# A change to a kernel

A Trainium2 kernel in Tile. Each change is traced through the code before it is run; then its result is given, and at the end why.

## The inputs

From the reference program:

~~~python
kernel_name = 'mk_sandwich_d1_jaxref_r4_75e187'
~~~

The reference program's inputs, by name, type and shape:

~~~text
L0_attn_hidden_states: float32 [8, 512, 1024]
L0_attn_Wq: float32 [1024, 1024]
L0_attn_Wk: float32 [1024, 1024]
L0_attn_Wv: float32 [1024, 1024]
L0_attn_Wo: float32 [1024, 1024]
L0_ffn_weight: float32 [1024, 1024]
L0_ffn_bias: float32 [1024]
L0_ffn_lora_A: float32 [3, 16, 1024]
L0_ffn_lora_B: float32 [3, 1024, 16]
L0_ffn_lora_start_indices: int32 [4]
~~~

## The kernel

This version passes the check below.

~~~python
from collections import defaultdict
from contextlib import ExitStack
import concourse.bass as bass
import concourse.tile as tile
from concourse import mybir
from concourse.bass import ts
from concourse.masks import make_identity
from concourse._compat import with_exitstack
F32 = mybir.dt.float32
I32 = mybir.dt.int32
AF = mybir.ActivationFunctionType
ALU = mybir.AluOpType
PSUM = bass.MemoryType.PSUM
DRAM = bass.MemoryType.DRAM
P = 128
B, S, E = 8, 512, 1024
HEADS, HD = 16, 64
NT = S // P
NK = E // P
NH = NK // 2
HT = S // 2
NQUAD = HEADS // 4
HALF = 512
NLORA, RANK = 3, 16
NR = NLORA * RANK
EPS = 1e-5
MASK_VAL = -1e9
PRODUCTS = [
    ("L11", "R11", "a"),
    ("S2", "T2", "b"),
    ("S1", "T1", "c"),
    ("S3", "T3", "b"),
    ("L12", "R21", "a"),
    ("L22", "T4", "d"),
    ("S4", "R22", "c"),
]
NP = len(PRODUCTS)
class Product:
    def __init__(self, nc, pool, tmp, shape, name, mm, dest, extra=None):
        self.nc, self.pool, self.tmp, self.shape, self.name = nc, pool, tmp, shape, name
        self.mm, self.dest, self.extra = mm, dest, extra or {}
        self.acc, self.t = {}, {}
    def product(self, n):
        left, right, a = PRODUCTS[n]
        first = a not in self.acc
        if first:
            self.acc[a] = self.pool.tile(self.shape, F32, tag="acc", name=f"acc{a}_{self.name}")
        self.mm(self.acc[a], left, right, first, self.extra.get(n))
    def _tmp(self, n):
        self.t[n] = self.tmp.tile(self.shape, F32, tag=n, name=f"{n}_{self.name}")
        return self.t[n]
    def drain(self, n):
        nc, t, acc = self.nc, self.t, self.acc
        add = lambda out, x, a: nc.vector.tensor_tensor(out, acc[a], x, op=ALU.add)
        if n == 1:
            nc.scalar.copy(self._tmp("p1"), acc["a"])
        elif n == 2:
            add(self._tmp("u2"), t["p1"], "b")
        elif n == 4:
            add(self._tmp("u3"), t["p1"], "b")
            add(self.dest(1, 1), t["u3"], "c")
        elif n == 5:
            nc.scalar.copy(self.dest(0, 0), acc["a"])
        elif n == 6:
            add(self.dest(1, 0), t["u3"], "d")
        elif n == 7:
            add(self.dest(0, 1), t["u2"], "c")
@with_exitstack
def sandwich_kernel(
    ctx: ExitStack,
    tc: tile.TileContext,
    x: bass.AP,
    wq: bass.AP,
    wk: bass.AP,
    wv: bass.AP,
    wo: bass.AP,
    wf: bass.AP,
    lora_a: bass.AP,
    lora_b: bass.AP,
    bias: bass.AP,
    starts: bass.AP,
    rope: bass.AP,
    lora_idx: bass.AP,
    out: bass.AP,
):
    nc = tc.nc
    ctx.enter_context(tc.manual_schedule())
    const = ctx.enter_context(tc.tile_pool(name="const", bufs=1))
    dram = ctx.enter_context(tc.tile_pool(name="dram", bufs=1, space=DRAM))
    ident = const.tile([P, P], F32, name="ident")
    make_identity(nc, ident)
    eps = const.tile([P, 1], F32, name="eps")
    nc.gpsimd.memset(eps, EPS)
    eps_sd = const.tile([P, 1], F32, name="eps_sd")
    def moments(pool, src, mv, name):
        st = pool.tile([P, 2, 6], F32, tag="bnst", name=f"bnst_{name}")
        for g in range(2):
            nc.vector.bn_stats(st[:, g, :], src[:, ts(g, HALF)])
        nc.vector.bn_aggr(mv, st)
    def rstd_of(pool, var, n, name):
        sd = pool.tile([P, n], F32, tag="sd", name=f"sd_{name}")
        nc.scalar.activation(sd, var, AF.Sqrt, bias=eps, scale=1.0)
        rs = pool.tile([P, n], F32, tag="rstd", name=f"rstd_{name}")
        nc.vector.reciprocal(rs, sd)
        return rs
    def normed(dst, src, mean, rs):
        nc.vector.tensor_scalar(dst, src, mean, rs, op0=ALU.subtract, op1=ALU.mult)
    def left_sums(L, s1, s2, s4):
        L11, L12, L21, L22 = (L[f"L{n}"] for n in ("11", "12", "21", "22"))
        L.update(S1=s1, S2=s2, S3=L21, S4=s4)
        return [
            lambda eng: eng.tensor_tensor(s1, L21, L22, op=ALU.add),
            lambda eng: eng.tensor_tensor(s2, s1, L11, op=ALU.subtract),
            lambda eng: eng.tensor_tensor(L21, L11, L21, op=ALU.subtract),
            lambda eng: eng.tensor_tensor(s4, L12, s2, op=ALU.subtract),
        ]
    def right_sums(eng, R, t1, t2, t3, t4):
        eng.tensor_tensor(t1, R["R12"], R["R11"], op=ALU.subtract)
        eng.tensor_tensor(t2, R["R22"], t1, op=ALU.subtract)
        eng.tensor_tensor(t3, R["R22"], R["R12"], op=ALU.subtract)
        eng.tensor_tensor(t4, R["R21"], t2, op=ALU.subtract)
        R.update(T1=t1, T2=t2, T3=t3, T4=t4)
    attn = [dram.tile([P, NK, S], F32, name=f"attn_{b}") for b in range(B)]
    phase_a = ExitStack()
    streams = ExitStack()
    qkvp = phase_a.enter_context(tc.tile_pool(name="qkv", bufs=2))
    work = phase_a.enter_context(tc.tile_pool(name="work", bufs=2))
    small = phase_a.enter_context(tc.tile_pool(name="small", bufs=4))
    ac = phase_a.enter_context(tc.tile_pool(name="ac", bufs=1))
    ps_p = phase_a.enter_context(tc.tile_pool(name="ps_p", bufs=3, space=PSUM))
    ps_s = phase_a.enter_context(tc.tile_pool(name="ps_s", bufs=1, space=PSUM))
    ps_t = phase_a.enter_context(tc.tile_pool(name="ps_t", bufs=2, space=PSUM))
    ps_v = phase_a.enter_context(tc.tile_pool(name="ps_v", bufs=1, space=PSUM))
    xp = streams.enter_context(tc.tile_pool(name="xp", bufs=4, side="right"))
    xtp = streams.enter_context(tc.tile_pool(name="xtp", bufs=2, side="right"))
    wp = streams.enter_context(tc.tile_pool(name="wp", bufs=2, side="right"))
    xs, rs_x, mv_x = {}, {}, {}
    def load_x(b, t):
        xs[b, t] = xp.tile([P, E], F32, tag="x", name=f"x_{b}_{t}")
        nc.sync.dma_start(out=xs[b, t], in_=x[b, ts(t, P), :])
    def stats_x(b, t):
        if t % 2 == 0:
            mv_x[b, t // 2] = small.tile([P, 2, 2], F32, tag="mv", name=f"mv_{b}_{t}")
        moments(small, xs[b, t], mv_x[b, t // 2][:, t % 2, :], f"{b}_{t}")
    def rstd_x(b, h):
        rs_x[b, h] = rstd_of(small, mv_x[b, h][:, :, 1], 2, f"x{b}_{h}")
    def norm_x(b, t):
        h, c = divmod(t, 2)
        normed(xs[b, t], xs[b, t], mv_x[b, h][:, c, 0:1], rs_x[b, h][:, c : c + 1])
    xr = {}
    def open_xt(b):
        xr[b] = {
            n: xtp.tile([P, NH, HT], F32, tag=n, name=f"{n}_{b}")
            for n in ("R11", "R12", "R21", "R22", "T1", "T2", "T4")
        }
    def transpose_x(b, t, g):
        pt = ps_t.tile([P, NH, P], F32, tag="tp", name=f"ptx_{b}_{t}_{g}")
        for k in range(NH):
            nc.tensor.transpose(pt[:, k, :], xs[b, t][:, ts(NH * g + k, P)], ident)
        return pt
    def keep_xt(b, t, g, pt):
        j, c = divmod(t, 2)
        nc.scalar.copy(xr[b][f"R{g + 1}{j + 1}"][:, :, ts(c, P)], pt)
    def sums_x(b, eng):
        R = xr[b]
        right_sums(eng, R, R["T1"], R["T2"], R["R12"], R["T4"])
    def prepare_x(b):
        ev = defaultdict(list)
        for t in range(NT):
            ev[t].append(lambda t=t: load_x(b, t))
        ev[8].append(lambda: open_xt(b))
        for t in range(NT):
            ev[6 + 2 * t + (t // 2) * 6].append(lambda t=t: stats_x(b, t))
        for h in range(2):
            ev[10 + 10 * h].append(lambda h=h: rstd_x(b, h))
            for c in range(2):
                ev[12 + 10 * h + c].append(lambda h=h, c=c: norm_x(b, 2 * h + c))
        at = [21, 22, 23, 30, 31, 32, 42, 43]
        for n in range(8):
            t, g = divmod(n, 2)
            ev[at[n]].append(("pe", lambda t=t, g=g: transpose_x(b, t, g)))
            ev[at[n]].append(("post", lambda pt, t=t, g=g: keep_xt(b, t, g, pt)))
        ev[46].append(lambda: sums_x(b, nc.gpsimd))
        return ev
    cos = ac.tile([P, S], F32, name="cos")
    sin = ac.tile([P, S], F32, name="sin")
    mask = ac.tile([P, S], F32, name="mask")
    w_in = {"q": wq, "k": wk, "v": wv}
    ws = {}
    def slab_of(n):
        u, w = divmod(n, 3)
        return u, "qkv"[w]
    N_SLABS = 3 * B * NQUAD
    def load_w(n):
        if n >= N_SLABS:
            return
        u, w = slab_of(n)
        raw = wp.tile([P, 2, 2, NH, P], F32, tag="raw", bufs=3, name=f"w{w}_{u}")
        nc.sync.dma_start(out=raw, in_=w_in[w][u % NQUAD])
        ws[n] = {f"L{i + 1}{j + 1}": raw[:, i, j] for i in range(2) for j in range(2)}
    def sums_w(n, eng):
        if n >= N_SLABS:
            return
        u, w = slab_of(n)
        c = wp.tile([P, 3, NH, P], F32, tag="sums", name=f"s{w}_{u}")
        for op in left_sums(ws[n], c[:, 0], c[:, 1], c[:, 2]):
            op(eng)
    heads = {}
    def open_heads(u):
        heads[u] = {
            "q": qkvp.tile([P, 2, S], F32, tag="q", name=f"q_{u}"),
            "k": qkvp.tile([P, 2, S], F32, tag="k", name=f"k_{u}"),
            "v": qkvp.tile([P, NT, 2 * P], F32, tag="v", name=f"v_{u}"),
        }
    def slab(n):
        u, w = slab_of(n)
        R, L = xr[u // NQUAD], ws[n]
        name = f"{w}{u}"
        if w == "v":
            def mm(acc, left, right, first, _):
                for c in range(2):
                    for k in range(NH):
                        nc.tensor.matmul(
                            acc[:, ts(c, P)],
                            lhsT=R[right][:, k, ts(c, P)],
                            rhs=L[left][:, k, :],
                            start=(first and c == 0 and k == 0),
                            stop=True,
                            skip_group_check=True,
                        )
            def dest(i, j):
                return heads[u]["v"][:, 2 * j : 2 * j + 2, ts(i, P)]
            return Product(nc, ps_p, work, [P, HT], name, mm, dest), None
        eo = [work.tile([P, S], F32, tag="eo"[i] + "w", name=f"{'eo'[i]}{name}") for i in range(2)]
        def mm(acc, left, right, first, _):
            for k in range(NH):
                nc.tensor.matmul(
                    acc,
                    lhsT=L[left][:, k, :],
                    rhs=R[right][:, k, :],
                    start=(first and k == 0),
                    stop=True,
                    skip_group_check=True,
                )
        return Product(nc, ps_p, work, [P, HT], name, mm, lambda i, j: eo[i][:, ts(j, HT)]), eo
    def rotate(n, eo, step, m):
        u, w = slab_of(n)
        e, o = eo
        if step == 0:
            for i in range(4):
                m[i] = work.tile([P, S], F32, tag=f"m{i}", bufs=1, name=f"m{i}{w}_{u}")
            nc.vector.tensor_tensor(m[0], e, cos, op=ALU.mult)
            nc.vector.tensor_tensor(m[1], o, sin, op=ALU.mult)
            nc.gpsimd.tensor_tensor(m[0], m[0], m[1], op=ALU.add)
        elif step == 1:
            nc.vector.tensor_tensor(m[2], o, cos, op=ALU.mult)
            nc.vector.tensor_tensor(m[3], e, sin, op=ALU.mult)
            nc.gpsimd.tensor_tensor(m[2], m[2], m[3], op=ALU.add)
        else:
            for c in range(2):
                for h in range(4):
                    r = (h % 2) * HD + c * 32
                    nc.sync.dma_start(
                        out=heads[u][w][r : r + 32, h // 2, :],
                        in_=m[2 * c][h * 32 : (h + 1) * 32, :],
                    )
    class Pair:
        def __init__(self, u, i):
            self.u, self.i = u, i
            self.name = f"{u}_{i}"
            self.pr, self.sm, self.ps = {}, {}, {}
        def scores(self, qbs):
            qT, kT = heads[self.u]["q"], heads[self.u]["k"]
            ps = ps_s.tile([P, 2, S], F32, tag="s", name=f"s_{self.name}_{qbs[0]}")
            at = 0
            for qb in qbs:
                L = (qb + 1) * P
                for j in range(2):
                    r = slice(j * HD, (j + 1) * HD)
                    nc.tensor.matmul(
                        ps[:, j, at : at + L],
                        lhsT=qT[r, self.i, ts(qb, P)],
                        rhs=kT[r, self.i, :L],
                        start=True,
                        stop=True,
                    )
                self.ps[qb] = ps[:, :, at : at + L]
                at += L
        def exps(self, qbs):
            pr = work.tile([P, 2, S], F32, tag="pr", bufs=4, name=f"pr_{self.name}_{qbs[0]}")
            at = 0
            for qb in qbs:
                L = (qb + 1) * P
                v = self.pr[qb] = pr[:, :, at : at + L]
                at += L
                nm = small.tile([P, 2], F32, tag="nm", name=f"nm_{self.name}_{qb}")
                sm = self.sm[qb] = small.tile([P, 2], F32, tag="sm", name=f"sm_{self.name}_{qb}")
                for j in range(2):
                    nc.vector.tensor_tensor_reduce(
                        out=v[:, j, :],
                        in0=self.ps[qb][:, j, :],
                        in1=mask[:, S - L :],
                        scale=-1.0 / HD**0.5,
                        scalar=3.0e38,
                        op0=ALU.add,
                        op1=ALU.min,
                        accum_out=nm[:, j : j + 1],
                    )
                    nc.scalar.activation(
                        v[:, j, :], v[:, j, :], AF.Exp,
                        bias=nm[:, j : j + 1], scale=-1.0, accum_out=sm[:, j : j + 1],
                    )
        def scale(self, qbs):
            for qb in qbs:
                rs = small.tile([P, 2], F32, tag="rs", name=f"rs_{self.name}_{qb}")
                nc.vector.reciprocal(rs, self.sm[qb])
                for j in range(2):
                    v = self.pr[qb][:, j, :]
                    nc.scalar.mul(v, v, rs[:, j : j + 1])
        def transpose(self, qbs):
            if qbs[0] == 0:
                self.pT = [
                    work.tile([P, NT, S], F32, tag="pT", name=f"pT_{self.name}_{j}")
                    for j in range(2)
                ]
            self.pt = []
            for j in range(2):
                pt = ps_t.tile([P, NT, P], F32, tag="tp", name=f"ptp_{self.name}_{qbs[0]}_{j}")
                n = 0
                for qb in qbs:
                    for kb in range(qb + 1):
                        nc.tensor.transpose(pt[:, n, :], self.pr[qb][:, j, ts(kb, P)], ident)
                        n += 1
                self.pt.append(pt)
        def keep(self, qbs):
            for j in range(2):
                copy = nc.scalar.copy if j == 0 else nc.vector.tensor_copy
                if qbs[0] == 0:
                    copy(self.pT[j][:, 0, 0 : 2 * P], self.pt[j][:, 0:2, :])
                    copy(self.pT[j][:, 1, P : 2 * P], self.pt[j][:, 2, :])
                else:
                    (qb,) = qbs
                    copy(self.pT[j][:, : qb + 1, ts(qb, P)], self.pt[j][:, : qb + 1, :])
        def values(self):
            v = heads[self.u]["v"]
            self.po = po = ps_v.tile([P, S], F32, tag="v", name=f"po_{self.name}")
            for kb in range(NT):
                for j in range(2):
                    c = (2 * self.i + j) * HD
                    nc.tensor.matmul(
                        po[j * HD : (j + 1) * HD, kb * P :],
                        lhsT=v[:, kb, c : c + HD],
                        rhs=self.pT[j][:, kb, kb * P :],
                        start=(kb == 0),
                        stop=(kb == NT - 1),
                    )
        def store(self):
            b, quad = divmod(self.u, NQUAD)
            ao = work.tile([P, S], F32, tag="ao", name=f"ao_{self.name}")
            nc.vector.tensor_copy(ao, self.po)
            nc.sync.dma_start(out=attn[b][:, 2 * quad + self.i, :], in_=ao)
        def events(self):
            A, B2, C = (0, 1), (2,), (3,)
            return {
                0: [("pe", lambda: self.scores(A)), ("post", lambda _: self.exps(A))],
                2: [("pe", lambda: self.scores(B2)), ("post", lambda _: self.exps(B2))],
                3: [lambda: self.scale(A)],
                4: [
                    ("pe", lambda: self.transpose(A)), ("post", lambda _: self.keep(A)),
                    ("pe", lambda: self.scores(C)), ("post", lambda _: self.exps(C)),
                ],
                5: [lambda: self.scale(B2)],
                6: [("pe", lambda: self.transpose(B2)), ("post", lambda _: self.keep(B2))],
                7: [lambda: self.scale(C)],
                8: [("pe", lambda: self.transpose(C)), ("post", lambda _: self.keep(C))],
                10: [("pe", self.values), ("post", lambda _: self.store())],
            }
    U = B * NQUAD
    events = defaultdict(list)
    PER = 3 * NP
    def run(tick, filler):
        evs = events.pop(tick, [])
        got = []
        for e in evs:
            if isinstance(e, tuple) and e[0] == "pe":
                got.append(e[1]())
        if filler:
            filler()
        got = iter(got)
        for e in evs:
            if not isinstance(e, tuple):
                e()
            elif e[0] == "post":
                e[1](next(got))
    def add(at, evs):
        for k, v in evs.items():
            events[at + k] += v
    pending = []
    def unit_filler(u, base):
        fill = {}
        for w in range(3):
            n = 3 * u + w
            cell = {}
            def go(p, n=n, w=w, cell=cell):
                if p == 0:
                    if w == 0:
                        open_heads(u)
                    cell["s"], cell["eo"] = slab(n)
                    load_w(n + 2)
                cell["s"].product(p)
                if p == 0:
                    while pending:
                        pending.pop()()
                if p:
                    cell["s"].drain(p)
                if p == 1:
                    sums_w(n + 1, nc.gpsimd)
                if p == NP - 1:
                    pending.append(lambda: cell["s"].drain(NP))
                    if cell["eo"] is not None:
                        m = {}
                        for k in range(3):
                            events[base + w * NP + NP + 1 + k].append(
                                lambda k=k: rotate(n, cell["eo"], k, m)
                            )
            for p in range(NP):
                fill[w * NP + p] = lambda p=p, go=go: go(p)
        return fill
    nc.scalar.activation(eps_sd, eps, AF.Sqrt)
    for t in range(NT):
        load_x(0, t)
        if t == 1:
            load_w(0)
    load_w(1)
    nc.sync.dma_start(out=cos, in_=rope[0])
    nc.sync.dma_start(out=sin, in_=rope[1])
    nc.gpsimd.memset(mask, 0.0)
    nc.gpsimd.affine_select(
        out=mask[:, S - P :], in_=mask[:, S - P :], compare_op=ALU.is_ge, fill=MASK_VAL,
        base=0, pattern=[[-1, P]], channel_multiplier=1,
    )
    sums_w(0, nc.gpsimd)
    open_xt(0)
    for t in range(NT):
        mv = small.tile([P, 2], F32, tag="mv0", name=f"mv0_{t}")
        moments(small, xs[0, t], mv, f"0_{t}")
        rs = rstd_of(small, mv[:, 1:2], 1, f"x0_{t}")
        normed(xs[0, t], xs[0, t], mv[:, 0:1], rs)
        for g in range(2):
            keep_xt(0, t, g, transpose_x(0, t, g))
    sums_x(0, nc.vector)
    fill = unit_filler(0, -PER)
    for k in range(PER):
        run(k - PER, fill[k])
    NS = 2 * B
    aT = {}
    def blocks(s):
        b, t = divmod(s, 2)
        return b, (t, t + 2)
    def load_slab(s):
        b, tt = blocks(s)
        aT[s] = ap.tile([P, NK, 2, P], F32, tag="aT", bufs=2, name=f"aT_{s}")
        for j in range(2):
            nc.sync.dma_start(out=aT[s][:, :, j, :], in_=attn[b][:, :, ts(tt[j], P)])
    def sums(pool, t, tag, name, eng):
        R = {f"R{g + 1}{j + 1}": t[:, ts(g, NH), j, :] for g in range(2) for j in range(2)}
        c = pool.tile([P, 4, NH, P], F32, tag=tag, name=f"{tag}_{name}")
        right_sums(eng, R, c[:, 0], c[:, 1], c[:, 2], c[:, 3])
        return R
    for u in range(U):
        base = u * PER
        b, quad = divmod(u, NQUAD)
        add(base, Pair(u, 0).events())
        add(base + 10, Pair(u, 1).events())
        if quad == 0 and b + 1 < B:
            add(base, prepare_x(b + 1))
        if u + 1 < U:
            fill = unit_filler(u + 1, base)
            for k in range(PER):
                run(base + k, fill[k])
        else:
            while pending:
                pending.pop()()
            streams.close()
            wop = tc.alloc_tile_pool(name="wo", bufs=1, side="right")
            ap = tc.alloc_tile_pool(name="ap", bufs=1, side="right")
            def load_halves(pool, src, name):
                W = {}
                for n in ("L11", "L21", "L22", "L12"):
                    W[n] = pool.tile([P, NH, HALF], F32, name=f"{name}_{n}")
                    nc.sync.dma_start(out=W[n], in_=src[int(n[1]) - 1, int(n[2]) - 1])
                s = [pool.tile([P, NH, HALF], F32, name=f"{name}_{n}") for n in ("S1", "S2", "S4")]
                return W, left_sums(W, *s)
            Wo, wo_sums = load_halves(wop, wo, "wo")
            load_slab(0)
            aR = {0: sums(ap, aT[0], "aS", 0, nc.gpsimd)}
            for op in wo_sums:
                op(nc.gpsimd)
            for k in range(PER + 1):
                run(base + k, None)
    assert not events, sorted(events)
    phase_a.close()
    with ExitStack() as a:
        wfp = a.enter_context(tc.tile_pool(name="wf", bufs=1))
        lc = a.enter_context(tc.tile_pool(name="lc", bufs=1))
        big = a.enter_context(tc.tile_pool(name="big", bufs=1))
        rows = a.enter_context(tc.tile_pool(name="rows", bufs=2))
        small = a.enter_context(tc.tile_pool(name="small2", bufs=6))
        tmp = a.enter_context(tc.tile_pool(name="tmp2", bufs=1))
        ps_p = a.enter_context(tc.tile_pool(name="ps_p2", bufs=4, space=PSUM))
        ps_t = a.enter_context(tc.tile_pool(name="ps_t2", bufs=2, space=PSUM))
        ps_h = a.enter_context(tc.tile_pool(name="ps_h", bufs=1, space=PSUM))
        xin, xT, o = {}, {}, {}
        def load_xin(s):
            b, tt = blocks(s)
            for j in range(2):
                xin[s, j] = rows.tile([P, E], F32, tag="xr", name=f"xr_{s}_{j}")
                nc.sync.dma_start(out=xin[s, j], in_=x[b, ts(tt[j], P), :])
        Wf, wf_sums = load_halves(wfp, wf, "wf")
        load_xin(0)
        la_sb = lc.tile([P, NK, HD], F32, name="la_sb")
        nc.gpsimd.memset(la_sb, 0.0)
        nc.sync.dma_start(out=la_sb[:, :, 0:NR], in_=lora_a.rearrange("(k p) r -> p k r", p=P))
        lb_sb = lc.tile([P, E], F32, name="lb_sb")
        nc.gpsimd.memset(lb_sb, 0.0)
        nc.sync.dma_start(out=lb_sb[0:NR, :], in_=lora_b)
        nc.sync.dma_start(out=lb_sb[HD : HD + NR, :], in_=lora_b)
        nc.sync.dma_start(out=lb_sb[NR : NR + 1, :], in_=bias)
        lbd = lc.tile([P, HALF], F32, name="lbd")
        nc.gpsimd.tensor_tensor(lbd, lb_sb[:, 0:HALF], lb_sb[:, HALF:E], op=ALU.subtract)
        idx_sb = lc.tile([P, B + 2], F32, name="idx_sb")
        nc.sync.dma_start(out=idx_sb, in_=lora_idx)
        st_i = lc.tile([P, 4], I32, name="st_i")
        nc.sync.dma_start(out=st_i, in_=starts.to_broadcast([P, 4]))
        st_f = lc.tile([P, 4], F32, name="st_f")
        nc.vector.tensor_copy(st_f, st_i)
        le = lc.tile([P, 4, B], F32, name="le")
        for n in range(4):
            nc.vector.tensor_scalar(
                le[:, n, :], idx_sb[:, 2:], st_f[:, n : n + 1], None, op0=ALU.is_ge
            )
        sel = lc.tile([P, B], F32, name="sel")
        low = lc.tile([P, B], F32, name="low")
        nc.vector.tensor_scalar(low, le[:, 0, :], -1.0, 2.0, op0=ALU.mult, op1=ALU.add)
        nc.vector.tensor_tensor(low, low, le[:, 1, :], op=ALU.mult)
        nc.vector.tensor_tensor(low, low, le[:, 0, :], op=ALU.add)
        nc.vector.tensor_scalar(sel, le[:, 3, :], 3.0, None, op0=ALU.add)
        nc.vector.tensor_tensor(sel, sel, low, op=ALU.subtract)
        nc.vector.tensor_tensor(sel, sel, le[:, 2, :], op=ALU.mult)
        nc.vector.tensor_tensor(sel, sel, low, op=ALU.add)
        nc.vector.tensor_scalar(sel, sel, idx_sb[:, 0:1], None, op0=ALU.is_equal)
        hts = {}
        def attn_out(s):
            o[s] = [rows.tile([P, E], F32, tag="o", bufs=4, name=f"o_{s}_{j}") for j in range(2)]
            def mm(acc, left, right, first, _):
                for k in range(NH):
                    nc.tensor.matmul(
                        acc, lhsT=aR[s][right][:, k, :], rhs=Wo[left][:, k, :],
                        start=(first and k == 0), stop=True, skip_group_check=True,
                    )
            dest = lambda i, j: o[s][j][:, ts(i, HALF)]
            return Product(nc, ps_p, tmp, [P, HALF], f"o{s}", mm, dest)
        ys = {}
        def feed_forward(s):
            ys[s] = [rows.tile([P, E], F32, tag="y", name=f"y_{s}_{j}") for j in range(2)]
            R, ht = xT[s], hts[s]
            lora = {
                2: (1, lb_sb[:, HALF:E]), 4: (0, lb_sb[:, 0:HALF]),
                5: (0, lb_sb[:, HALF:E]), 6: (1, lbd),
            }
            def mm(acc, left, right, first, extra):
                for k in range(NH):
                    nc.tensor.matmul(
                        acc, lhsT=R[right][:, k, :], rhs=Wf[left][:, k, :],
                        start=(first and k == 0), stop=True, skip_group_check=True,
                    )
                if extra:
                    j, rhs = extra
                    nc.tensor.matmul(
                        acc, lhsT=ht[:, ts(j, P)], rhs=rhs,
                        start=False, stop=True, skip_group_check=True,
                    )
            dest = lambda i, j: ys[s][j][:, ts(i, HALF)]
            return Product(nc, ps_p, tmp, [P, HALF], f"f{s}", mm, dest, lora)
        st = {}
        def stats(key, src, h, j, mv):
            if (key, j) not in st:
                st[key, j] = small.tile([P, 2, 6], F32, tag="bnst", name=f"bn_{key}_{j}")
            nc.vector.bn_stats(st[key, j][:, h, :], src[:, ts(h, HALF)])
        def rstd(key):
            mv = small.tile([P, 2, 2], F32, tag="mv", name=f"mv_{key}")
            for j in range(2):
                nc.vector.bn_aggr(mv[:, j, :], st.pop((key, j)))
            return mv, rstd_of(small, mv[:, :, 1], 2, key)
        xn = {}
        def ln_o(s):
            for j in range(2):
                for h in range(2):
                    stats(f"o{s}", o[s][j], h, j, None)
            mv, rs = rstd(f"o{s}")
            for j in range(2):
                normed(o[s][j], o[s][j], mv[:, j, 0:1], rs[:, j : j + 1])
                nc.gpsimd.tensor_tensor(o[s][j], o[s][j], xin[s, j], op=ALU.add)
        def ln_x(s):
            for j in range(2):
                for h in range(2):
                    stats(f"x{s}", o[s][j], h, j, None)
            mv, rs = rstd(f"x{s}")
            for j in range(2):
                xn[s, j] = rows.tile([P, E], F32, tag="xn", name=f"xn_{s}_{j}")
                normed(xn[s, j], o[s][j], mv[:, j, 0:1], rs[:, j : j + 1])
        x1t = {}
        def transpose_x1(s, j, g):
            if (s not in x1t):
                x1t[s] = big.tile([P, NK, 2, P], F32, tag="xT", name=f"xT_{s}")
            pt = ps_t.tile([P, NH, P], F32, tag="tp", name=f"ptf_{s}_{j}_{g}")
            for k in range(NH):
                nc.tensor.transpose(pt[:, k, :], xn[s, j][:, ts(NH * g + k, P)], ident)
            return pt
        def keep_x1(s, j, g, pt):
            nc.scalar.copy(x1t[s][:, ts(g, NH), j, :], pt)
        def lora_in(s):
            ph = ps_h.tile([P, 2 * P], F32, tag="h", name=f"ph_{s}")
            for k in range(NK):
                r = (k % 2) * HD
                nc.tensor.matmul(
                    ph[r : r + HD, :], lhsT=la_sb[:, k, :], rhs=x1t[s][:, k, :, :],
                    start=(k < 2), stop=(k >= NK - 2),
                )
            return ph
        def lora_keep(s, ph):
            b = s // 2
            hts[s] = lc.tile([P, 2 * P], F32, tag="ht", bufs=2, name=f"ht_{s}")
            nc.vector.tensor_scalar(
                hts[s], ph, sel[:, b : b + 1], idx_sb[:, 1:2], op0=ALU.mult, op1=ALU.add
            )
        def finish(s, j):
            b, tt = blocks(s)
            y = ys[s][j]
            mv = small.tile([P, 2], F32, tag="mvy", name=f"mvy_{s}_{j}")
            moments(small, y, mv, f"y{s}_{j}")
            rs = rstd_of(small, mv[:, 1:2], 1, f"y{s}_{j}")
            last = s == NS - 1 and j == 1
            for h in range(2 if last else 1):
                c = ts(h, HALF) if last else slice(0, E)
                normed(y[:, c], y[:, c], mv[:, 0:1], rs)
                eng = nc.vector if h else nc.gpsimd
                eng.tensor_tensor(y[:, c], y[:, c], o[s][j][:, c], op=ALU.add)
                nc.sync.dma_start(out=out[b, ts(tt[j], P), c], in_=y[:, c])
        for n, op in enumerate(wf_sums):
            events[4 + n].append(lambda op=op: op(nc.vector))
        order = [("o", 0)]
        for s in range(NS):
            if s + 1 < NS:
                order.append(("o", s + 1))
            order.append(("f", s))
        pending = []
        for g, (kind, s) in enumerate(order):
            base = g * NP
            if kind == "o":
                events[base + NP].append(lambda s=s: ln_o(s))
                events[base + NP + 2].append(lambda s=s: ln_x(s))
                at = base + NP + 4 if s == 0 else base + 2 * NP + (0 if s + 1 < NS else 0)
                for n in range(4):
                    j, gg = divmod(n, 2)
                    events[at + n // 2].append(("pe", lambda s=s, j=j, gg=gg: transpose_x1(s, j, gg)))
                    events[at + n // 2].append(("post", lambda pt, s=s, j=j, gg=gg: keep_x1(s, j, gg, pt)))
                events[at + 2].append(("pe", lambda s=s: lora_in(s)))
                events[at + 2].append(("post", lambda ph, s=s: lora_keep(s, ph)))
                events[at + 2].append(
                    lambda s=s: xT.__setitem__(s, sums(big, x1t[s], "xS", s, nc.gpsimd))
                )
                if s + 1 < NS:
                    events[base].append(lambda s=s: load_slab(s + 1))
                    events[base + 3].append(lambda s=s: load_xin(s + 1) if s == 0 else None)
                    if s:
                        events[base + NP + 3].append(lambda s=s: load_xin(s + 1))
                    nxt = base + NP + (0 if s == 0 else 3)
                    events[nxt - 1].append(
                        lambda s=s: aR.__setitem__(s + 1, sums(ap, aT[s + 1], "aS", s + 1, nc.gpsimd))
                    )
            else:
                events[base + NP - 1].append(lambda s=s: finish(s, 0))
                events[base + NP].append(lambda s=s: finish(s, 1))
        for g, (kind, s) in enumerate(order):
            base = g * NP
            cell = {}
            for p in range(NP):
                def fill(p=p):
                    if p == 0:
                        cell["p"] = attn_out(s) if kind == "o" else feed_forward(s)
                    cell["p"].product(p)
                    if p == 0:
                        while pending:
                            pending.pop()()
                    else:
                        cell["p"].drain(p)
                    if p == NP - 1:
                        c = cell["p"]
                        pending.append(lambda: c.drain(NP))
                if kind == "f" and s == NS - 1 and p == 0:
                    while pending:
                        pending.pop()()
                    for k in sorted(k for k in events if k < base + 3):
                        run(k, None)
                run(base + p, fill)
        while pending:
            pending.pop()()
        for k in sorted(events):
            run(k, None)
    ap.release()
    wop.release()
_OUTS = [((B, S, E), "float32")]
def _shape_constants():
    import numpy as np
    inv_freq = np.float32(1.0) / np.power(
        np.float32(10000.0), np.arange(0, HD, 2, dtype=np.float32) / np.float32(HD)
    )
    ang = np.arange(S, dtype=np.float32)[:, None] * inv_freq[None, :]
    rope = np.stack([np.tile(np.cos(ang).T, (4, 1)), np.tile(np.sin(ang).T, (4, 1))])
    idx = np.zeros((P, B + 2), np.float32)
    idx[:, 0] = -1
    for r in (0, HD):
        idx[r : r + NR, 0] = np.arange(NR) // RANK + 2
    idx[NR, 1] = 1
    idx[:, 2:] = np.arange(B)[None, :]
    return rope.astype(np.float32), idx
def kernel(
    L0_attn_hidden_states,
    L0_attn_Wq,
    L0_attn_Wk,
    L0_attn_Wv,
    L0_attn_Wo,
    L0_ffn_weight,
    L0_ffn_bias,
    L0_ffn_lora_A,
    L0_ffn_lora_B,
    L0_ffn_lora_start_indices,
):
    import numpy as np
    import concourse.bacc as bacc
    from concourse.bass_utils import run_bass_kernel_spmd
    def by_quads(w):
        w = np.asarray(w).reshape(2, NH, P, NQUAD, 2, P)
        return w.transpose(3, 2, 4, 0, 1, 5)
    def even_odd(w):
        w = np.asarray(w).reshape(E, NQUAD, 4, HD // 2, 2)
        return w.transpose(0, 1, 4, 2, 3).reshape(E, E)
    def by_halves(w):
        return np.asarray(w).reshape(2, NH, P, 2, HALF).transpose(3, 0, 2, 1, 4)
    rope, idx = _shape_constants()
    given = {
        "x": L0_attn_hidden_states,
        "wq": by_quads(even_odd(L0_attn_Wq)),
        "wk": by_quads(even_odd(L0_attn_Wk)),
        "wv": by_quads(L0_attn_Wv),
        "wo": by_halves(L0_attn_Wo),
        "wf": by_halves(np.asarray(L0_ffn_weight).T),
        "lora_a": np.asarray(L0_ffn_lora_A).reshape(NR, E).T,
        "lora_b": np.asarray(L0_ffn_lora_B).transpose(0, 2, 1).reshape(NR, E),
        "bias": np.asarray(L0_ffn_bias).reshape(1, E),
        "starts": np.asarray(L0_ffn_lora_start_indices).reshape(1, 4),
        "rope": rope,
        "lora_idx": idx,
    }
    nc = bacc.Bacc("TRN2", target_bir_lowering=False, num_devices=1, dynamic_dma_scratch_size=1024)
    arrays, args = {}, []
    for name, a in given.items():
        a = np.ascontiguousarray(a)
        arrays[f"in_{name}_dram"] = a
        args.append(
            nc.dram_tensor(
                f"in_{name}_dram", a.shape, mybir.dt.from_np(a.dtype), kind="ExternalInput"
            ).ap()
        )
    for i, (shape, dtype) in enumerate(_OUTS):
        args.append(
            nc.dram_tensor(
                f"out_{i}_dram", shape, mybir.dt.from_np(np.dtype(dtype)), kind="ExternalOutput"
            ).ap()
        )
    with tile.TileContext(nc) as tc:
        sandwich_kernel(tc, *args)
    r = run_bass_kernel_spmd(nc, [arrays], core_ids=[0])
    return r.results[0]["out_0_dram"]
~~~

## The check

Each version is built for the chip and then run in the instruction-level simulator with its race detector on. The run must end, and the outputs must be finite and agree with the reference within bounds. A version can fail by a data race, a semaphore race, a deadlock, NaN or inf, wrong values, a read of memory that it has not written, or a refusal by the build. The simulator fills memory that was never written with NaN and refuses most reads of bytes that still belong to an earlier tile. Tile gives a tile its slot at its first write; tiles of one tag take their slots in the order in which the code first writes them, while other ready work may be reordered; a deadlock over slots is found when the kernel is built.

## Change 1, to the kernel above

~~~diff
--- before.py
+++ after.py
@@ -25,6 +25,7 @@
 NR = NLORA * RANK
 EPS = 1e-5
 MASK_VAL = -1e9
+ALL = slice(None)
 PRODUCTS = [
     ("L11", "R11", "a"),
     ("S2", "T2", "b"),
@@ -109,10 +110,10 @@
         L11, L12, L21, L22 = (L[f"L{n}"] for n in ("11", "12", "21", "22"))
         L.update(S1=s1, S2=s2, S3=L21, S4=s4)
         return [
-            lambda eng: eng.tensor_tensor(s1, L21, L22, op=ALU.add),
-            lambda eng: eng.tensor_tensor(s2, s1, L11, op=ALU.subtract),
-            lambda eng: eng.tensor_tensor(L21, L11, L21, op=ALU.subtract),
-            lambda eng: eng.tensor_tensor(s4, L12, s2, op=ALU.subtract),
+            lambda eng, k=ALL: eng.tensor_tensor(s1[:, k], L21[:, k], L22[:, k], op=ALU.add),
+            lambda eng, k=ALL: eng.tensor_tensor(s2[:, k], s1[:, k], L11[:, k], op=ALU.subtract),
+            lambda eng, k=ALL: eng.tensor_tensor(L21[:, k], L11[:, k], L21[:, k], op=ALU.subtract),
+            lambda eng, k=ALL: eng.tensor_tensor(s4[:, k], L12[:, k], s2[:, k], op=ALU.subtract),
         ]
     def right_sums(eng, R, t1, t2, t3, t4):
         eng.tensor_tensor(t1, R["R12"], R["R11"], op=ALU.subtract)
@@ -130,10 +131,10 @@
     ps_p = phase_a.enter_context(tc.tile_pool(name="ps_p", bufs=3, space=PSUM))
     ps_s = phase_a.enter_context(tc.tile_pool(name="ps_s", bufs=1, space=PSUM))
     ps_t = phase_a.enter_context(tc.tile_pool(name="ps_t", bufs=2, space=PSUM))
-    ps_v = phase_a.enter_context(tc.tile_pool(name="ps_v", bufs=1, space=PSUM))
     xp = streams.enter_context(tc.tile_pool(name="xp", bufs=4, side="right"))
     xtp = streams.enter_context(tc.tile_pool(name="xtp", bufs=2, side="right"))
     wp = streams.enter_context(tc.tile_pool(name="wp", bufs=2, side="right"))
+    pw = streams.enter_context(tc.tile_pool(name="pw", bufs=2, side="right"))
     xs, rs_x, mv_x = {}, {}, {}
     def load_x(b, t):
         xs[b, t] = xp.tile([P, E], F32, tag="x", name=f"x_{b}_{t}")
@@ -175,7 +176,7 @@
             ev[10 + 10 * h].append(lambda h=h: rstd_x(b, h))
             for c in range(2):
                 ev[12 + 10 * h + c].append(lambda h=h, c=c: norm_x(b, 2 * h + c))
-        at = [21, 22, 23, 30, 31, 32, 42, 43]
+        at = [20, 22, 23, 30, 32, 33, 41, 43]
         for n in range(8):
             t, g = divmod(n, 2)
             ev[at[n]].append(("pe", lambda t=t, g=g: transpose_x(b, t, g)))
@@ -230,8 +231,8 @@
                         )
             def dest(i, j):
                 return heads[u]["v"][:, 2 * j : 2 * j + 2, ts(i, P)]
-            return Product(nc, ps_p, work, [P, HT], name, mm, dest), None
-        eo = [work.tile([P, S], F32, tag="eo"[i] + "w", name=f"{'eo'[i]}{name}") for i in range(2)]
+            return Product(nc, ps_p, pw, [P, HT], name, mm, dest), None
+        eo = [pw.tile([P, S], F32, tag="eo"[i] + "w", name=f"{'eo'[i]}{name}") for i in range(2)]
         def mm(acc, left, right, first, _):
             for k in range(NH):
                 nc.tensor.matmul(
@@ -242,13 +243,13 @@
                     stop=True,
                     skip_group_check=True,
                 )
-        return Product(nc, ps_p, work, [P, HT], name, mm, lambda i, j: eo[i][:, ts(j, HT)]), eo
+        return Product(nc, ps_p, pw, [P, HT], name, mm, lambda i, j: eo[i][:, ts(j, HT)]), eo
     def rotate(n, eo, step, m):
         u, w = slab_of(n)
         e, o = eo
         if step == 0:
             for i in range(4):
-                m[i] = work.tile([P, S], F32, tag=f"m{i}", bufs=1, name=f"m{i}{w}_{u}")
+                m[i] = pw.tile([P, S], F32, tag=f"m{i}", bufs=1, name=f"m{i}{w}_{u}")
             nc.vector.tensor_tensor(m[0], e, cos, op=ALU.mult)
             nc.vector.tensor_tensor(m[1], o, sin, op=ALU.mult)
             nc.gpsimd.tensor_tensor(m[0], m[0], m[1], op=ALU.add)
@@ -269,23 +270,20 @@
             self.u, self.i = u, i
             self.name = f"{u}_{i}"
             self.pr, self.sm, self.ps = {}, {}, {}
-        def scores(self, qbs):
+        def scores(self, order):
             qT, kT = heads[self.u]["q"], heads[self.u]["k"]
-            ps = ps_s.tile([P, 2, S], F32, tag="s", name=f"s_{self.name}_{qbs[0]}")
-            at = 0
-            for qb in qbs:
+            ps = ps_s.tile([P, 3, S], F32, tag="s", name=f"s_{self.name}_{order[0][0]}")
+            for qb, j, bank, at in order:
                 L = (qb + 1) * P
-                for j in range(2):
-                    r = slice(j * HD, (j + 1) * HD)
-                    nc.tensor.matmul(
-                        ps[:, j, at : at + L],
-                        lhsT=qT[r, self.i, ts(qb, P)],
-                        rhs=kT[r, self.i, :L],
-                        start=True,
-                        stop=True,
-                    )
-                self.ps[qb] = ps[:, :, at : at + L]
-                at += L
+                r = slice(j * HD, (j + 1) * HD)
+                self.ps[qb, j] = ps[:, bank, at : at + L]
+                nc.tensor.matmul(
+                    self.ps[qb, j],
+                    lhsT=qT[r, self.i, ts(qb, P)],
+                    rhs=kT[r, self.i, :L],
+                    start=True,
+                    stop=True,
+                )
         def exps(self, qbs):
             pr = work.tile([P, 2, S], F32, tag="pr", bufs=4, name=f"pr_{self.name}_{qbs[0]}")
             at = 0
@@ -295,10 +293,10 @@
                 at += L
                 nm = small.tile([P, 2], F32, tag="nm", name=f"nm_{self.name}_{qb}")
                 sm = self.sm[qb] = small.tile([P, 2], F32, tag="sm", name=f"sm_{self.name}_{qb}")
-                for j in range(2):
+                for j in (1, 0):
                     nc.vector.tensor_tensor_reduce(
                         out=v[:, j, :],
-                        in0=self.ps[qb][:, j, :],
+                        in0=self.ps[qb, j],
                         in1=mask[:, S - L :],
                         scale=-1.0 / HD**0.5,
                         scalar=3.0e38,
@@ -343,7 +341,7 @@
                     copy(self.pT[j][:, : qb + 1, ts(qb, P)], self.pt[j][:, : qb + 1, :])
         def values(self):
             v = heads[self.u]["v"]
-            self.po = po = ps_v.tile([P, S], F32, tag="v", name=f"po_{self.name}")
+            self.po = po = ps_t.tile([P, S], F32, tag="tp", name=f"po_{self.name}")
             for kb in range(NT):
                 for j in range(2):
                     c = (2 * self.i + j) * HD
@@ -361,19 +359,24 @@
             nc.sync.dma_start(out=attn[b][:, 2 * quad + self.i, :], in_=ao)
         def events(self):
             A, B2, C = (0, 1), (2,), (3,)
+            three = [(1, 0, 2, 0), (2, 1, 1, 0), (2, 0, 0, 0), (0, 1, 1, 3 * P), (0, 0, 0, 3 * P),
+                     (1, 1, 2, 2 * P)]
             return {
-                0: [("pe", lambda: self.scores(A)), ("post", lambda _: self.exps(A))],
-                2: [("pe", lambda: self.scores(B2)), ("post", lambda _: self.exps(B2))],
+                0: [
+                    ("pe", lambda: self.scores(three)),
+                    ("post", lambda _: [self.exps(A), self.exps(B2)]),
+                ],
                 3: [lambda: self.scale(A)],
                 4: [
                     ("pe", lambda: self.transpose(A)), ("post", lambda _: self.keep(A)),
-                    ("pe", lambda: self.scores(C)), ("post", lambda _: self.exps(C)),
+                    ("pe", lambda: self.scores([(3, 0, 0, 0), (3, 1, 1, 0)])),
+                    ("post", lambda _: self.exps(C)),
                 ],
                 5: [lambda: self.scale(B2)],
                 6: [("pe", lambda: self.transpose(B2)), ("post", lambda _: self.keep(B2))],
                 7: [lambda: self.scale(C)],
                 8: [("pe", lambda: self.transpose(C)), ("post", lambda _: self.keep(C))],
-                10: [("pe", self.values), ("post", lambda _: self.store())],
+                10 + self.i: [("pe", self.values), ("post", lambda _: self.store())],
             }
     U = B * NQUAD
     events = defaultdict(list)
@@ -441,13 +444,17 @@
     )
     sums_w(0, nc.gpsimd)
     open_xt(0)
-    for t in range(NT):
-        mv = small.tile([P, 2], F32, tag="mv0", name=f"mv0_{t}")
-        moments(small, xs[0, t], mv, f"0_{t}")
-        rs = rstd_of(small, mv[:, 1:2], 1, f"x0_{t}")
-        normed(xs[0, t], xs[0, t], mv[:, 0:1], rs)
-        for g in range(2):
-            keep_xt(0, t, g, transpose_x(0, t, g))
+    first = {}
+    for t in range(NT + 1):
+        if t < NT:
+            mv = small.tile([P, 2], F32, tag="mv0", name=f"mv0_{t}")
+            moments(small, xs[0, t], mv, f"0_{t}")
+            first[t] = mv, rstd_of(small, mv[:, 1:2], 1, f"x0_{t}")
+        if t:
+            mv, rs = first[t - 1]
+            normed(xs[0, t - 1], xs[0, t - 1], mv[:, 0:1], rs)
+            for g in range(2):
+                keep_xt(0, t - 1, g, transpose_x(0, t - 1, g))
     sums_x(0, nc.vector)
     fill = unit_filler(0, -PER)
     for k in range(PER):
@@ -493,6 +500,8 @@
                 return W, left_sums(W, *s)
             Wo, wo_sums = load_halves(wop, wo, "wo")
             load_slab(0)
+            wfp = tc.alloc_tile_pool(name="wf", bufs=1, side="right")
+            Wf, wf_sums = load_halves(wfp, wf, "wf")
             aR = {0: sums(ap, aT[0], "aS", 0, nc.gpsimd)}
             for op in wo_sums:
                 op(nc.gpsimd)
@@ -501,7 +510,6 @@
     assert not events, sorted(events)
     phase_a.close()
     with ExitStack() as a:
-        wfp = a.enter_context(tc.tile_pool(name="wf", bufs=1))
         lc = a.enter_context(tc.tile_pool(name="lc", bufs=1))
         big = a.enter_context(tc.tile_pool(name="big", bufs=1))
         rows = a.enter_context(tc.tile_pool(name="rows", bufs=2))
@@ -516,7 +524,6 @@
             for j in range(2):
                 xin[s, j] = rows.tile([P, E], F32, tag="xr", name=f"xr_{s}_{j}")
                 nc.sync.dma_start(out=xin[s, j], in_=x[b, ts(tt[j], P), :])
-        Wf, wf_sums = load_halves(wfp, wf, "wf")
         load_xin(0)
         la_sb = lc.tile([P, NK, HD], F32, name="la_sb")
         nc.gpsimd.memset(la_sb, 0.0)
@@ -648,7 +655,8 @@
                 eng.tensor_tensor(y[:, c], y[:, c], o[s][j][:, c], op=ALU.add)
                 nc.sync.dma_start(out=out[b, ts(tt[j], P), c], in_=y[:, c])
         for n, op in enumerate(wf_sums):
-            events[4 + n].append(lambda op=op: op(nc.vector))
+            for k in range(NH):
+                events[2 + (NH * n + k) * 11 // 16].append(lambda op=op, k=k: op(nc.vector, k))
         order = [("o", 0)]
         for s in range(NS):
             if s + 1 < NS:
@@ -708,6 +716,7 @@
             pending.pop()()
         for k in sorted(events):
             run(k, None)
+    wfp.release()
     ap.release()
     wop.release()
 _OUTS = [((B, S, E), "float32")]
~~~

### Trace

1. Hunks in order.
- `ALL` and `left_sums`: each sum takes an optional index `k`.
- `ps_v` removed; new SBUF pool `pw` in `streams`, right side.
- `prepare_x`: transpose ticks become `[20, 22, 23, 30, 32, 33, 41, 43]`, tag "tp".
- `slab`, `rotate`: p1, u2, u3, ew, ow, m0..m3 move from `work` to `pw`.
- `scores`: tile `[P, 3, S]`, explicit (qb, j, bank, at) list.
- `exps`: j order (1, 0), reads `self.ps[qb, j]`.
- `values`: `po` now in `ps_t`, tag "tp".
- `events`: blocks 0, 1, 2 scored together at tick 0; values at `10 + self.i`.
- Prologue: norm and transposes lag the statistics by one tile.
- `wf` pool allocated and loaded during the last unit; `wf_sums` split by k; `wfp.release()`.

2. PSUM space. `ps_p` 3 banks, `ps_s` one slot of 3 × 2 KiB = 3 banks, `ps_t` 2 banks: 8 of 8. `po` is `[P, 512]` fp32, 2 KiB, the same as a "tp" tile. It fits.

3. SBUF space, KiB per partition. Left side in phase A: qkv 24; work now pr 16, pT 16, ao 4 = 36; ac 6; const and small about 2: 68. `streams`: xp 16, xtp 56, raw 24, sums 12, pw 22 (p1, u2, u3 6; ew, ow 8; m 8) = 130. Total 198, the same as before the move. After `streams.close()`: wo 56, ap 24, wf 56 = 136, total 204. With `dynamic_dma_scratch_size=1024` the limit is near 223, and even against 208 the sum holds. Phase B keeps the same tiles; only wf's side changes. Release order wf, ap, wo reverses the allocation order.

4. Is `pw` used after `streams.close()`? The filler for unit 15 runs at base 14·21; its rotates fall at w·7 + 8 + k, at most tick 17, inside that unit. The last drain is flushed by `while pending` just before the close. The last unit's pairs touch `heads`, `work`, `small`, `ac` only. Closed.

5. Slots of tag "tp" (2 slots); `run` issues all "pe" events of a tick before the posts. Users per unit: Pair 0 transposes at 4, 6, 8 (two tiles each), `po` at 10; Pair 1 transposes at 14, 16, 18, `po` at 10 + 11 = 21, tick 0 of the next unit. `prepare_x` ticks modulo 21: 20, 1, 2, 9, 11, 12, 20, 1. None falls on 4, 6, 8, 10, 14, 16, 18 or 0. No tick allocates more than two tiles, and each is freed by a post of its own tick. The last loop runs `PER + 1` ticks, so tick 21 is consumed and `assert not events` holds. Tick 20 transposes t = 0, normed at 12; tick 30 transposes t = 1, g = 1; tick 32 transposes t = 2, normed at 22; `sums_x` at 46 follows 43. At tick 21 `values` reads `heads[u]["v"]`; the qkv pool has two slots and unit u+2's v is first written near tick 21 + 18. No slot cycle.

6. Score layout of `three`, with L = (qb + 1)·128:
- (1,0): bank 2, columns 0..256, rows 0..63
- (2,1): bank 1, 0..384, rows 64..127
- (2,0): bank 0, 0..384, rows 0..63
- (0,1): bank 1, 384..512, rows 64..127
- (0,0): bank 0, 384..512, rows 0..63
- (1,1): bank 2, 256..512, rows 64..127

Columns are disjoint and in range. Every matmul has `start=True`, which clears bits and not data, and nothing accumulates, so the values survive. All six keys read by `exps(A)` and `exps(B2)` are written. Tags "nm" and "sm" take three tiles at tick 0 and a fourth at tick 4, within 4 slots; "pr" takes three per pair of 4.

7. Do two row tiles write one bank? `r = slice(j * HD, (j + 1) * HD)` sets the start partition of `lhsT` and `rhs`, so j = 0 is the row tile at 0 and j = 1 the row tile at 64, each with K = 64. Before the change `ps[:, j, ...]` gave each row tile its own bank. Banks 0 and 1 keep that property, as does the tick-4 list. Bank 2 does not: (1,0) writes it from rows 0..63 and (1,1) from rows 64..127, both over all 128 output partitions, so all four quadrants. The Trainium skill, "PSUM — Partial Sum Buffer", states that different row tiles may not access one bank at once, that software must synchronise them, and that such a pair raised the collision error on the chip.

8. What separates the first matmul from the sixth? Both write the single tile `ps`, on disjoint columns, from one engine. Tile gives two TensorE instructions queue order only, and its bank tracker serialises pairs of two engines. No semaphore is written in `scores`. The Trainium skill, "TensorE: Matmul & The Clock Gate", states that matmuls start and end in program order, but that matmuls on different row groups run concurrently, a few nanoseconds apart. The list is arranged so that (2,0) and (0,0) use the same rows as (1,0) and lie between the two bank-2 writes. They occupy the same row group after it, which in practice delays the sixth matmul: (1,1) starts after (0,0) starts, and (0,0) streams after (2,0), 384 columns, which streams after (1,0). That is a timing argument and carries weight on the chip, but it is no wait on the completion of (1,0). The printed lines hold nothing that orders the end of the first write before the start of the sixth. How the race detector counts intervening matmuls on the same rows is not shown, and the Trainium skill does not say.

9. Split `wf_sums`. Index n·4 + k maps to tick 2 + ⌊11i/16⌋: i = 0 gives 2, i = 7 gives 6, i = 15 gives 12. The order is monotone, so S1, S2, S3 (in place over L21 after S1 read it) and S4 follow in sequence per k. The order list is o0, o1, f0, so f0 begins at tick 14, after 12. `s1[:, k]` is `[P, 512]` in SBUF, legal on VectorE. `[:, ALL]` leaves the other callers unchanged.

10. Prologue. Tags "mv0" and "rstd" have 4 slots, with two live at a time; t = 4 handles tile 3. The Wf loads read DRAM input only. Both close.

11. Weighing. Space, slots, indices and values all close. One hazard is new: bank 2 of `ps` written by two row tiles with no semaphore between them, first met at tick 0 of unit 0 and repeated in every pair. The interleaved same-row matmuls could satisfy a detector that reasons on row-group order, which leaves a real chance of a pass. On the printed lines the pair has queue order only, which is the one case where that order is not enough, so the forecast is a PSUM bank conflict reported as a data race.

Verdict before the run: it fails with a data race (chance of passing: 42 in 100).

### Result

The version failed with a data race.

~~~text
PsumBankConflict: PSUM bank conflict (core 0): PE WRITE(s_0_0_1_454) and the earlier PE WRITE(s_0_0_1_454) both use PSUM bank 5, partitions 0-31, and nothing orders them: the earlier instruction is PE instruction #145 and engine PE is only synchronized with PE instructions through #120. PSUM collision: two Tensor Engine matmuls from different row tiles (stationary operands at SBUF partitions 0 and 64, tiling mode 64x128) write the same PSUM bank quadrant (partitions 0-127 and 0-127) without ordering. The PE array runs different row tiles of one tiling mode concurrently; on trn2 this is NRT error 1004 (PSUM_COLLISION) at 4 or more fp32 columns per matmul and silently wrong sums at 1-2 columns.
Prior Instruction I-455 :  PE Matmult wait:S[DMAHW2_49]>=32 out=[dt.float32@s_0_0_1_454_set+1024:[[1536, 128], [1, 256]]] in=[dt.float32@k_0_238_set:[[1024, 64], [1, 256]], dt.float32@q_0_237_set+128:[[1024, 64], [1, 128]]] start_tensor_calc=True stop_tensor_calc=True tile_size=(64, 128) tile_position=(0, 0) 
Current Instruction I-460 :  PE Matmult out=[dt.float32@s_0_0_1_454_set+1280:[[1536, 128], [1, 256]]] in=[dt.float32@k_0_238_set+65536:[[1024, 64], [1, 256]], dt.float32@q_0_237_set+65664:[[1024, 64], [1, 128]]] start_tensor_calc=True stop_tensor_calc=True tile_size=(64, 128) tile_position=(64, 0)  update:S[PE_49]+=6
~~~

## Trying a fix

Steps 7 and 8 found this: I-455 is (1,0), at byte 1024 of bank 5, and I-460 is (1,1), at byte 1280; PE's own synchronization ends at #120, before #145. The row tiles need separate banks; the second "tp" slot is free at both scoring ticks.

~~~diff
--- before.py
+++ after.py
@@ -274,8 +274,11 @@
             qT, kT = heads[self.u]["q"], heads[self.u]["k"]
             ps = ps_s.tile([P, 3, S], F32, tag="s", name=f"s_{self.name}_{order[0][0]}")
+            banks = [ps[:, n] for n in range(3)]
+            if len(order) > 2:
+                banks.append(ps_t.tile([P, S], F32, tag="tp", name=f"s3_{self.name}"))
             for qb, j, bank, at in order:
                 L = (qb + 1) * P
                 r = slice(j * HD, (j + 1) * HD)
-                self.ps[qb, j] = ps[:, bank, at : at + L]
+                self.ps[qb, j] = banks[bank][:, at : at + L]
                 nc.tensor.matmul(
                     self.ps[qb, j],
@@ -361,5 +364,5 @@
             A, B2, C = (0, 1), (2,), (3,)
             three = [(1, 0, 2, 0), (2, 1, 1, 0), (2, 0, 0, 0), (0, 1, 1, 3 * P), (0, 0, 0, 3 * P),
-                     (1, 1, 2, 2 * P)]
+                     (1, 1, 3, 0)]
             return {
                 0: [
~~~

Banks 0 and 2 now take only row tile 0; bank 1 and the borrowed tile only row tile 64. PSUM stays at 8 banks. Ticks 0 and 10 then hold two "tp" tiles each, `po` and this one, both freed by posts of that tick, and no `transpose_x` falls there, so no slot cycle should form. Remaining risks are a fault hidden behind the first one, such as in the new right-side `wf` pool. Chance of passing: 88 in 100.

The patched version passed the check.

The run confirms that the changed kernel passes with `(1, 1)` in a "tp" tile; the patched version was not run on a chip. This cures the fault: the blocks of ticks 0 and 10 are still scored together. It gives up slack, since both "tp" slots can be taken there. No hunk was tested alone. "at byte 1024 of bank 5" and "at byte 1280" are false: 1024 and 1280 count fp32 elements from the start of the tile, so within bank 5 the two outputs start at bytes 0 and 1024. "The row tiles need separate banks" is too strict: a wait for the first write before the second would also meet the rule.

## Why change 1 failed

The rule, stated in the message and in the Trainium skill, "PSUM — Partial Sum Buffer": different row tiles of one tiling mode may not write one bank × quadrant at once, disjoint columns notwithstanding, and software must synchronize them. Before the change `ps[:, j, at : at + L]` in a `[P, 2, S]` tile gave each row tile its own bank. On a chip such a pair gives error 1004 when the writes overlap; whether the intervening same-row matmuls keep these two apart was not run.

The trace in hindsight. Steps 6 and 7 decided it, and they hold. Step 4 miscounts the units: `U = B * NQUAD` is 32, so the last filler is that of unit 31 at base 30·21, not unit 15 at base 14·21. Its conclusion stands, because the rotates still end at tick 17 of that filler, before `streams.close()`. Its "only" is also too narrow: the last unit's pairs use `ident` in `const`, PSUM tiles and `attn` in DRAM as well, but nothing in `streams`. Step 8's open doubt is settled for the checker: the intervening matmuls on the same rows do not order the pair. Its timing argument for the chip remains not run. The patched version leans on step 5's count: no other "tp" tile but `po` is allocated at ticks 0 and 10.

To carry over. When matmul outputs are repacked into PSUM banks, list for each bank the start partitions of `lhsT`/`rhs` of every matmul that writes it. Two different row tiles of one tiling mode in one bank × quadrant need a wait or an explicit drain between them; disjoint columns and queue order do not supply one.
